# A change to a kernel

A Trainium2 kernel in Tile for eight cores. Each change is traced through the code before it is run; then its result is given, and at the end why.

## The reference

~~~python
import numpy as np
import jax
import jax.numpy as jnp
def _softmax(x, axis=-1):
    return jax.nn.softmax(x, axis=axis)
def _gelu(x):
    return jax.nn.gelu(x, approximate=True)
def _silu(x):
    return jax.nn.silu(x)
def _sigmoid(x):
    return jax.nn.sigmoid(x)
def _layernorm(x, axis=-1, eps=1e-05):
    m = jnp.mean(x, axis=axis, keepdims=True)
    v = jnp.var(x, axis=axis, keepdims=True)
    return (x - m) / jnp.sqrt(v + eps)
def _scatter_add(tgt, idx, src, axis=0):
    return tgt.at[idx].add(src)
def _segment_sum(src, seg, n):
    return jax.ops.segment_sum(src, seg, n)
kernel_name = 'mk_seq_postln_d1_jaxref_r8_5776bb'
def setup_float32(seed: int=0):
    np.random.seed(seed)
    _w = jnp.asarray
    def _L0_attn_setup():
        import jax, jax.numpy as jnp
        import numpy as np
        EMBED_DIM = 128
        VALUE_DIM = 256
        NUM_HEADS = 8
        KEY_DIM = EMBED_DIM // NUM_HEADS
        HEAD_DIM = VALUE_DIM // NUM_HEADS
        EPS = 1e-05
        B, S = (2, 256)
        def _xavier(k, shape, gain):
            a = gain * np.sqrt(6.0 / (shape[0] + shape[1]))
            return jax.random.uniform(k, shape, jnp.float32, -a, a)
        def _rel_pos(slen):
            lin = jnp.linspace(0.0, 1.0, KEY_DIM // 2)
            angle = jnp.repeat(1.0 / 10000.0 ** lin, 2)
            decay = jnp.log1p(-2.0 ** (-5.0 - jnp.arange(NUM_HEADS, dtype=jnp.float32)))
            idx = jnp.arange(slen, dtype=jnp.float32)
            sin = jnp.sin(idx[:, None] * angle[None, :])
            cos = jnp.cos(idx[:, None] * angle[None, :])
            diff = idx[:, None] - idx[None, :]
            m = jnp.where(diff[None] >= 0, jnp.exp(diff[None] * decay[:, None, None]), 0.0)
            m = m / jnp.sqrt(m.sum(-1, keepdims=True))
            return (sin, cos, m)
        def _rotate_every_two(x):
            x1 = x[..., ::2]
            x2 = x[..., 1::2]
            return jnp.stack((-x2, x1), axis=-1).reshape(x.shape)
        key = jax.random.key(0)
        ks = jax.random.split(key, 6)
        g = 2.0 ** (-2.5)
        return {'x': jax.random.normal(ks[0], (B, S, EMBED_DIM), jnp.float32), 'wq': _xavier(ks[1], (EMBED_DIM, EMBED_DIM), g), 'wk': _xavier(ks[2], (EMBED_DIM, EMBED_DIM), g), 'wv': _xavier(ks[3], (EMBED_DIM, VALUE_DIM), g), 'wg': _xavier(ks[4], (EMBED_DIM, VALUE_DIM), g), 'wo': _xavier(ks[5], (VALUE_DIM, EMBED_DIM), 1.0)}
    _L0_attn_in = _L0_attn_setup()
    def _L0_ffn_setup():
        import jax, jax.numpy as jnp
        import numpy as np
        E = 8
        H = 128
        F = 128
        K = 2
        B, T = (2, 128)
        key = jax.random.key(0)
        k1, k2, k3, k4 = jax.random.split(key, 4)
        return {'hidden_states': jax.random.normal(k1, (B, T, H), dtype=jnp.float32), 'router_weight': jax.random.normal(k2, (E, H), dtype=jnp.float32), 'gate_up_proj': jax.random.normal(k3, (E, 2 * F, H), dtype=jnp.float32), 'down_proj': jax.random.normal(k4, (E, H, F), dtype=jnp.float32)}
    _L0_ffn_in = _L0_ffn_setup()
    _d = {'L0_attn_x': _L0_attn_in['x'], 'L0_attn_wq': _L0_attn_in['wq'], 'L0_attn_wk': _L0_attn_in['wk'], 'L0_attn_wv': _L0_attn_in['wv'], 'L0_attn_wg': _L0_attn_in['wg'], 'L0_attn_wo': _L0_attn_in['wo'], 'L0_ffn_router_weight': _L0_ffn_in['router_weight'], 'L0_ffn_gate_up_proj': _L0_ffn_in['gate_up_proj'], 'L0_ffn_down_proj': _L0_ffn_in['down_proj']}
    _x0 = _d['L0_attn_x']
    _d['L0_attn_x'] = jax.random.normal(jax.random.fold_in(jax.random.key(0), 1), (8, 1024, 128), dtype=_x0.dtype)
    del _x0
    return _d
def reference_float32(L0_attn_x, L0_attn_wq, L0_attn_wk, L0_attn_wv, L0_attn_wg, L0_attn_wo, L0_ffn_router_weight, L0_ffn_gate_up_proj, L0_ffn_down_proj):
    def _L0_attn_ref(x, wq, wk, wv, wg, wo):
        import jax, jax.numpy as jnp
        import numpy as np
        EMBED_DIM = 128
        VALUE_DIM = 256
        NUM_HEADS = 8
        KEY_DIM = EMBED_DIM // NUM_HEADS
        HEAD_DIM = VALUE_DIM // NUM_HEADS
        EPS = 1e-05
        B, S = (2, 256)
        def _xavier(k, shape, gain):
            a = gain * np.sqrt(6.0 / (shape[0] + shape[1]))
            return jax.random.uniform(k, shape, jnp.float32, -a, a)
        def _rel_pos(slen):
            lin = jnp.linspace(0.0, 1.0, KEY_DIM // 2)
            angle = jnp.repeat(1.0 / 10000.0 ** lin, 2)
            decay = jnp.log1p(-2.0 ** (-5.0 - jnp.arange(NUM_HEADS, dtype=jnp.float32)))
            idx = jnp.arange(slen, dtype=jnp.float32)
            sin = jnp.sin(idx[:, None] * angle[None, :])
            cos = jnp.cos(idx[:, None] * angle[None, :])
            diff = idx[:, None] - idx[None, :]
            m = jnp.where(diff[None] >= 0, jnp.exp(diff[None] * decay[:, None, None]), 0.0)
            m = m / jnp.sqrt(m.sum(-1, keepdims=True))
            return (sin, cos, m)
        def _rotate_every_two(x):
            x1 = x[..., ::2]
            x2 = x[..., 1::2]
            return jnp.stack((-x2, x1), axis=-1).reshape(x.shape)
        b, s, _ = x.shape
        sin, cos, mask = _rel_pos(s)
        q = x @ wq
        k = x @ wk * KEY_DIM ** (-0.5)
        v = x @ wv
        g = x @ wg
        q = q.reshape(b, s, NUM_HEADS, KEY_DIM).transpose(0, 2, 1, 3)
        k = k.reshape(b, s, NUM_HEADS, KEY_DIM).transpose(0, 2, 1, 3)
        qr = q * cos + _rotate_every_two(q) * sin
        kr = k * cos + _rotate_every_two(k) * sin
        vr = v.reshape(b, s, NUM_HEADS, HEAD_DIM).transpose(0, 2, 1, 3)
        qk = jnp.einsum('bhik,bhjk->bhij', qr, kr) * mask[None]
        denom = jnp.clip(jnp.abs(jax.lax.stop_gradient(qk).sum(-1, keepdims=True)), 1.0, None)
        qk = qk / denom
        out = jnp.einsum('bhij,bhjd->bihd', qk, vr)
        out = out * jax.lax.rsqrt(jnp.mean(out * out, axis=-1, keepdims=True) + EPS)
        out = out.reshape(b, s, VALUE_DIM)
        out = jax.nn.silu(g) * out
        return out @ wo
    def _L0_ffn_ref(hidden_states, router_weight, gate_up_proj, down_proj):
        import jax, jax.numpy as jnp
        import numpy as np
        E = 8
        H = 128
        F = 128
        K = 2
        B, T = (2, 128)
        b, t, h_dim = hidden_states.shape
        h = hidden_states.reshape(-1, h_dim)
        logits = h @ router_weight.T
        probs = jax.nn.softmax(logits, axis=-1)
        top_v, top_i = jax.lax.top_k(probs, K)
        top_v = top_v / top_v.sum(axis=-1, keepdims=True)
        combine = (jax.nn.one_hot(top_i, E, dtype=top_v.dtype) * top_v[..., None]).sum(axis=1)
        combine = combine.T
        def body(acc, xs):
            gu, dp, w = xs
            gate, up = jnp.split(h @ gu.T, 2, axis=-1)
            out = jax.nn.silu(gate) * up @ dp.T
            return (acc + w[:, None] * out, None)
        acc0 = jnp.zeros_like(h)
        final, _ = jax.lax.scan(body, acc0, (gate_up_proj, down_proj, combine))
        return final.reshape(b, t, h_dim)
    x = L0_attn_x
    x = _layernorm(x + _L0_attn_ref(x, L0_attn_wq, L0_attn_wk, L0_attn_wv, L0_attn_wg, L0_attn_wo), axis=-1)
    x = _layernorm(x + _L0_ffn_ref(x, L0_ffn_router_weight, L0_ffn_gate_up_proj, L0_ffn_down_proj), axis=-1)
    return x
_drawn_inputs = setup_float32
def setup_float32(seed=0):
    import zlib
    import numpy as np
    out = dict(_drawn_inputs(seed))
    spreads = {}
    factors = {}
    for name, (base, spread) in spreads.items():
        noise = np.random.default_rng([zlib.crc32(name.encode()), seed]).standard_normal(out[name].shape)
        drawn = base * np.exp(spread * noise) if base else spread * noise
        out[name] = jnp.asarray(drawn.astype(out[name].dtype))
    for name, factor in factors.items():
        out[name] = (out[name] * factor).astype(out[name].dtype)
    return out
def setup_inputs():
    return {k: jnp.asarray(v).astype(jnp.bfloat16) for k, v in setup_float32(0).items()}
def reference(**inputs):
    out = reference_float32(**{k: v.astype(jnp.float32) for k, v in inputs.items()})
    return jax.tree.map(lambda v: v.astype(jnp.bfloat16), out)
~~~

## The kernel

This version passes the check below. Parts that the changes do not touch are left out, as marked.

~~~python
from collections import defaultdict
import ml_dtypes
import numpy as np
from concourse import bass, mybir
A = mybir.AluOpType
F = mybir.ActivationFunctionType
AX = mybir.AxisListType
bf = mybir.dt.bfloat16
f32 = mybir.dt.float32
i32 = mybir.dt.int32
u32 = mybir.dt.uint32
S, D, NH, KD, HD = 1024, 128, 8, 16, 32
NC_, G, GT = 8, 4, 256
EPS = 1e-5
def input_shard_spec():
    return {"L0_attn_x": (("core_a", "core_b", "hbm"), None, None)}
def _tables():
    lin = np.linspace(0.0, 1.0, KD // 2, dtype=np.float32)
    ang = np.repeat((1.0 / np.float32(10000.0) ** lin).astype(np.float32), 2).astype(np.float64)
    pos = np.arange(S, dtype=np.float64)
    ld = np.log1p(-(2.0 ** (-5.0 - np.arange(NH, dtype=np.float64))))
    cos, sin = np.cos(pos[:, None] * ang), np.sin(pos[:, None] * ang)
    sgn = np.where(np.arange(KD) % 2 == 0, -1.0, 1.0)
    norm = np.cumsum(np.exp(pos[:, None] * ld[None, :]), axis=0)
    qs = np.exp((pos[:, None] - S / 2) * ld) / np.sqrt(norm)
    ks = np.exp(-(pos[:, None] - S / 2) * ld) * KD**-0.5
    q = np.stack([cos[:, None, :] * qs[:, :, None], (sin * sgn)[:, None, :] * qs[:, :, None]], axis=2)
    q = q.reshape(S, 2, 128).transpose(2, 1, 0)
    k = np.stack([cos[:, None, :] * ks[:, :, None], (sin * sgn)[:, None, :] * ks[:, :, None]], axis=1)
    k = k.reshape(NC_, 128, 256).transpose(1, 0, 2)
    b = ml_dtypes.bfloat16
    return np.ascontiguousarray(q).astype(b), np.ascontiguousarray(k).astype(b)
def _consts():
    b = ml_dtypes.bfloat16
    eye = np.eye(128)
    tri = (np.arange(128)[:, None] <= np.arange(128)[None, :]).astype(np.float64)
    cen = eye - 1.0 / 128
    blk = (np.arange(128)[:, None] // 32 == np.arange(4)[None, :]).astype(np.float64)
    ones = np.ones((128, 1))
    return np.concatenate([eye, tri, cen, blk, blk / 32, ones], axis=1).astype(b)
def _sel():
    s = np.zeros((8, 10, 128))
    for h in range(8):
        s[h, h // 4, (h % 4) * 32 : (h % 4) * 32 + 32] = 1
        s[h, 2 + h] = 1
    return s.astype(ml_dtypes.bfloat16)
BA = [[68963.586, 25236.944, 7006.621, 24554.486], [37839.032, 16923.122, -1080.615, -44170.724], [36384.983, 22676.653, 19782.807, 19445.44]]
BM = [27863.216, 23139.639, 6842.299, 4783.428]
WINDOW = 0
HOT, MARGIN = 11849.736, 441.013
PREP, PREP2, PREP3 = 53920.212, 19581.169, 23484.552
ENG = {'K2_0': 'A', 'guT0': 'A', 'guT1': 'A', 'guT2': 'A', 'guT3': 'A', 'hT0': 'A', 'hT1': 'A', 'hT2': 'A', 'kr0': 'V', 'kr1': 'V', 'kr3': 'V', 'kr7': 'V', 'mine11': 'V', 'rT2': 'A', 'rT3': 'A', 'up01': 'A', 'up02': 'A', 'up10': 'A', 'up11': 'A', 'up13': 'A', 'up20': 'A', 'up30': 'A', 'up32': 'A', 'up33': 'A', 'wT1': 'A', 'wb00': 'V', 'wb01': 'V', 'wb02': 'V', 'wb20': 'V', 'wb32': 'V', 'wb33': 'V', 'xT0': 'A', 'xT1': 'A', 'xT2': 'A'}
WPE = ()
ROOT = (3,)
PARTS = [1, 1, 1, 2]
TICK, COLS, PHASE = 3413.0, 3060, 1813.0
DVE_MASK = [(2, 3), (2,), (0, 1, 2, 3), (0, 1, 2)]
POOL_W = [(0,), (3,), (3,), (0,)]
class Plan:
    CROSS = {"PE": 197, "V": 160, "A": 185, "P": 260, "D": 0}
    def __init__(self, banks):
        self.ops, self.banks = [], banks
    def op(self, eng, dur, reads, writes, fn, prio=0.0):
        pe = dur if eng == "PE" else None
        dur = pe[0] + 0.5 * pe[1] if pe else dur
        self.ops.append(dict(i=len(self.ops), e=eng, d=dur, pe=pe, r=list(reads), w=list(writes), fn=fn, p=prio, deps=set(), succ=set()))
    def solve(self):
        window = WINDOW
        ops = self.ops
        writers, readers = defaultdict(list), defaultdict(list)
        users = defaultdict(set)
        for o in ops:
            for b in o["r"]:
                o["deps"].update(writers[b])
                readers[b].append(o["i"])
            for b in o["w"]:
                o["deps"].update(readers[b])
                o["deps"].update(writers[b])
                if readers[b]:
                    writers[b], readers[b] = [], []
                writers[b].append(o["i"])
            for b in o["r"] + o["w"]:
                if b[0] == "#":
                    users[b].add(o["i"])
            o["deps"].discard(o["i"])
        for o in ops:
            for j in o["deps"]:
                ops[j]["succ"].add(o["i"])
        rank = [0.0] * len(ops)
        for o in reversed(ops):
            t = 0.0
            for j in o["succ"]:
                t = max(t, rank[j] + self.lat(o, ops[j]))
            rank[o["i"]] = t + o["d"]
        fin, free = {}, defaultdict(float)
        left = {b: set(u) for b, u in users.items()}
        held, slots = {}, [(0.0, ())] * self.banks
        ndeps = [len(o["deps"]) for o in ops]
        ready = {o["i"]: 0.0 for o in ops if not o["deps"]}
        order, ticks, last = [], defaultdict(float), {}
        while ready:
            best = {}
            for i, t in ready.items():
                o = ops[i]
                need = [b for b in o["w"] if b[0] == "#" and b not in held]
                if need:
                    if len(slots) < len(need):
                        continue
                    t = max(t, sorted(slots)[len(need) - 1][0])
                t = max(t, free[o["e"]])
                for b in o["r"] + o["w"]:
                    if b in last and last[b][0] != o["e"]:
                        t = max(t, last[b][1])
                best.setdefault(o["e"], []).append((t, i))
# ... lines 115 to 123 left out
            del ready[i]
            extra = [last[b][2] for b in o["r"] + o["w"] if b in last and last[b][0] != o["e"]]
            for b in o["w"]:
                if b[0] == "#" and b not in held:
                    held[b] = True
                    slot = min(slots)
                    slots.remove(slot)
# ... lines 131 to 133 left out
            if o["e"] == "PE":
                gap = t - free["PE"] - 60
                while free["PE"] > 0 and gap > 0:
                    n = 256 * self.cycle(ticks, t - gap)
                    if gap < n:
# ... lines 139 to 184 left out
    def cycle(self, ticks, t):
        k = int((t + PHASE) // TICK)
        if ticks[k - 1] < COLS:
            return 0.835
        return 0.42 if ticks[k - 2] < COLS else 0.52
    def lat(self, a, b):
        if a["e"] == b["e"]:
            return {"PE": 0.0, "V": 127.0, "A": 130.0, "P": 60.0}.get(a["e"], 0.0)
        return self.CROSS.get(a["e"], 0)
def ps(n):
    return 1.042 * n + 68
def fast(n):
    return 0.52 * n + 68
def act(n):
    return 0.833 * n + 52
def pool(n):
    return 2.02 * n + 106
def mm(*n):
    return (sum(28.0 for k in n if k < 64), sum(k for k in n if k >= 64), sum(n))
def kernel(tc, ins, outs):
    nc = tc.nc
    V, SC, P, T = nc.vector, nc.scalar, nc.gpsimd, nc.tensor
# ... lines 207 to 212 left out
    iota_d = nc.inline_tensor(np.tile(np.arange(8, dtype=np.float32), (128, 1)), name="iota_c")
    with (
        tc.sbuf_pool(name="one", bufs=1) as one,
        tc.tile_pool(name="dr", bufs=1, space=bass.MemoryType.DRAM) as dr,
        tc.psum_pool(name="pst", bufs=1) as pst,
        tc.psum_pool(name="ps", bufs=6) as ps_pool,
    ):
        xs = one.tile([128, NC_, 128], bf, name="xs")
        cst = one.tile([128, 393], bf, name="cst")
        sel = one.tile([8, 10, 128], bf, name="sel")
        W = one.tile([128, 512], bf, name="W")
        wg = one.tile([128, 2, 128], bf, name="wg")
        wq = one.tile([128, 128], bf, name="wq")
        qtab = one.tile([128, 2, S], bf, name="qtab")
        ktab = one.tile([128, NC_, 256], bf, name="ktab")
        gu = one.tile([128, 16, 128], bf, name="gu")
        dn = one.tile([128, 8, 128], bf, name="dn")
        wo = one.tile([128, 2, 128], bf, name="wo")
        rw = one.tile([8, 128], bf, name="rw")
        iota = one.tile([128, 8], f32, name="iota")
# ... lines 233 to 257 left out
        identt = one.tile([128, 128], bf, name="identt")
# ... lines 259 to 262 left out
        zero = one.tile([128, 512], bf, name="zero")
        V.memset(zero[:], 0.0)
        v = one.tile([128, NC_, NH, 33], bf, name="v")
        V.memset(v[:, :, :, 32:33], 1.0)
        mhalf = one.tile([128, 2], f32, name="mhalf")
        V.memset(mhalf[:], -0.5)
        warm = one.tile([128, 1], f32, name="warm")
        epst = one.tile([128, 1], f32, name="epst")
        V.memset(epst[:], EPS)
        SC.activation(warm[:], zero[:, 0:1], F.Silu)
        def sb(shape, dt, name):
            return one.tile(shape, dt, name=name)
# ... lines 275 to 281 left out
        dnTc = sb([128, 8, 128], bf, "dnTc")
        Q2 = sb([128, 2, S], bf, "Q2")
        K2 = sb([128, 2, S], bf, "K2")
        kr = sb([128, NC_, NH, 2, KD], bf, "kr")
        kprod = sb([128, NC_, 2, 128], bf, "kprod")
        sgT = sb([128, 2, S], bf, "sgT")
        sm = [[sb([128, 2, 2, 128], bf, f"sm{g}_{r}") for r in range(4)] for g in range(G)]
        stb = [sb([128, 2, 33], bf, f"stb{i}") for i in range(NC_)]
        kb = [sb([128, 2, 4], bf, f"kb{i}") for i in range(NC_)]
        hT = sb([128, S], bf, "hT")
        wdr = [dr.tile([8, GT], bf, name=f"wdr{g}") for g in range(G)]
# ... lines 293 to 295 left out
        st = pst.tile([128, 512], f32, name="st_bank")[:, 0:66].rearrange("p (t d) -> p t d", t=2)
        plan = Plan(6)
        tiles = {}
        def bank(name, shape, dt):
            if name not in tiles:
                tiles[name] = ps_pool.tile(shape, dt, name="p_" + name[1:], tag="b")
            return tiles[name]
        def move(eng, n, dst, src):
            return (fast(n), lambda: V.tensor_copy(dst(), src())) if eng == "V" else (act(n), lambda: SC.copy(dst(), src()))
        def mop(key, n, reads, writes, dst, src, pr):
            eng = ENG.get(key, "V")
            d, fn = move(eng, n, dst, src)
            plan.op(eng, d, reads, writes, fn, pr)
# ... lines 309 to 315 left out
        wp = pst.tile([128, 512], f32, name="wp")
        def fill(n):
            for _ in range(n):
                T.matmul(wp[:, 0:256], lhsT=zero[:, 0:128], rhs=zero[:, 0:256], start=True, stop=True)
        def warmup():
            fill(4)
# ... lines 322 to 332 left out
        def make_xT(g, pr):
            def tr():
                p_ = bank(f"#xT{g}", [128, 2, 128], bf)
                for c in range(2):
                    T.transpose(p_[:, c], xs[:, 2 * g + c], ident)
            op("PE", mm(128, 128), [f"xs{g}", "ident"], [f"#xT{g}"], tr, pr)
            mop(
                f"xT{g}", 256, [f"#xT{g}"], [f"xT{g}"],
                lambda: xT[:, g * GT : g * GT + GT].rearrange("p (c t) -> p c t", c=2), lambda: tiles[f"#xT{g}"][:], pr,
            )
        def prep_router():
            def a1():
                T.transpose(bank("#rw", [128, 8], bf)[:], rw[:], ident[0:8, 0:8])
            op("V", 105, ["cst"], ["cx0"], lambda: V.tensor_copy(cx[:, 0:128], cen), PREP2)
            op("PE", mm(8), ["rw", "ident"], ["#rw"], a1, PREP2)
            op("V", 75, ["#rw"], ["rwT"], lambda: V.tensor_copy(rwT[:], tiles["#rw"][:]), PREP2)
            op("PE", mm(8), ["rwT", "cst"], ["#rwc"], lambda: T.matmul(bank("#rwc", [128, 8], f32)[:], lhsT=cen, rhs=rwT[:], start=True, stop=True), PREP2)
            op("V", 77, ["#rwc"], ["cx1"], lambda: V.tensor_scalar(cx[:, 128:136], tiles["#rwc"][:], 0.5, None, A.mult), PREP2)
            op("V", 77, ["#rwc", "cx1"], ["rw_lo"], lambda: V.scalar_tensor_tensor(cx[:, 136:144], tiles["#rwc"][:], 0.5, cx[:, 128:136], A.mult, A.subtract), PREP2)
            def a2():
                for k in range(2):
                    T.transpose(bank("#woT", [128, 2, 128], bf)[:, k], wo[:, k], ident)
            op("PE", mm(128, 128), ["wo", "ident"], ["#woT"], a2, PREP2)
            op("V", fast(256), ["#woT"], ["woT"], lambda: V.tensor_copy(woT[:], tiles["#woT"][:]), PREP2)
            def a3():
                pr = bank("#wr", [128, 2, 136], f32)
                for k in range(2):
                    T.matmul(pr[:, k], lhsT=woT[:, k], rhs=cx[:, 0:136], start=True, stop=False)
                    T.matmul(pr[:, k, 128:136], lhsT=woT[:, k], rhs=cx[:, 136:144], start=False, stop=True)
            op("PE", mm(136, 136, 8, 8), ["woT", "cx0", "cx1", "rw_lo"], ["#wr"], a3, PREP2)
            op("V", ps(272), ["#wr"], ["wo_c"], lambda: V.tensor_copy(wo_c[:, :, 0:136], tiles["#wr"][:]), PREP2)
# ... lines 364 to 366 left out
        def prep_experts():
            for b in range(4):
                def tr(b=b):
                    p_ = bank(f"#ew{b}", [128, 4, 128], bf)
                    for i in range(4):
                        T.transpose(p_[:, i], gu[:, b * 4 + i], ident)
# ... lines 373 to 377 left out
            for b in range(2):
                def tr(b=b):
                    p_ = bank(f"#ed{b}", [128, 4, 128], f32)
                    for i in range(4):
                        T.matmul(p_[:, i], lhsT=dn[:, b * 4 + i], rhs=cen, start=True, stop=True)
                op("PE", mm(128, 128, 128, 128), ["dn", "cst"], [f"#ed{b}"], tr, PREP3)
                op("A", act(512), [f"#ed{b}"], [f"dnT{b}"], lambda b=b: SC.activation(dnTc[:, b * 4 : b * 4 + 4], tiles[f"#ed{b}"][:], F.Copy, scale=0.5), PREP3)
        def project(g, pr):
            gs = slice(g * GT, g * GT + GT)
            xt, half = f"xT{g}", g // 2
            for nm, w0, need in (("k", 0, ["wk", "wk2"]), ("v", 256, ["wv"])):
                def kv(nm=nm, w0=w0):
                    p1 = bank(f"#{nm}{g}", [128, 2, 256], f32)
                    for cc in range(2):
                        c = 2 * g + cc
                        T.matmul(p1[:, cc], lhsT=xT[:, c * 128 : c * 128 + 128], rhs=W[:, w0 : w0 + 256], start=True, stop=True)
                op("PE", mm(256, 256), [xt] + need, [f"#{nm}{g}"], kv, pr)
            op(
# ... lines 396 to 407 left out
            for cc in range(2):
                c = 2 * g + cc
                def dup(c=c):
                    a0, a1 = (
                        kprod[:, c, s].rearrange("p (h d) -> p h d", h=NH).unsqueeze(2).to_broadcast([128, NH, 2, KD]) for s in range(2)
                    )
                    (V if ENG.get(f"kr{c}") == "V" else P).tensor_tensor(kr[:, c], a0, a1, A.add)
                eng = ENG.get(f"kr{c}", "P")
                op(eng, pool(256) if eng == "P" else fast(256), [f"kprod{g}"], [f"kr{c}"], dup, pr)
            def qm():
                p_ = bank(f"#q{g}", [128, 2, GT], f32)
                for t in range(2):
                    T.matmul(p_[:, t], lhsT=Wq2[:, t].rearrange("p h s d -> p (h s d)"), rhs=xT[:, gs], start=True, stop=True)
            op("PE", mm(512), [xt, "Wq2"], [f"#q{g}"], qm, pr)
            op(
                "V", ps(512), [f"#q{g}", f"qtab{half}"], [f"Q2_{g}"],
                lambda: V.tensor_tensor(Q2[:, :, gs], tiles[f"#q{g}"][:], qtab[:, :, gs], A.mult), pr,
            )
            def gm():
                p_ = bank(f"#g{g}", [128, 2, GT], f32)
                for t in range(2):
                    T.matmul(p_[:, t], lhsT=wg[:, t], rhs=xT[:, gs], start=True, stop=True)
            op("PE", mm(512), [xt, "wg"], [f"#g{g}"], gm, pr)
            op("A", act(512), [f"#g{g}"], [f"sgT{g}"], lambda: SC.activation(sgT[:, :, gs], tiles[f"#g{g}"][:], F.Silu), pr)
            def kt():
                pk = bank(f"#kT{g}", [128, 2, 2, 128], bf)
                for cc in range(2):
                    for t in range(2):
                        T.transpose(pk[:, t, cc], kr[:, 2 * g + cc, 4 * t : 4 * t + 4].rearrange("p h s d -> p (h s d)"), ident)
# ... lines 437 to 441 left out
        def scores(g, pr):
            for r2 in range(2):
                def sc(r2=r2):
                    tl = [bank(f"#s{g}{r}", [128, 2, 2, 128], f32) for r in (2 * r2, 2 * r2 + 1)]
                    for cc in range(2):
                        sl = slice((2 * g + cc) * 128, (2 * g + cc) * 128 + 128)
                        for t in range(2):
                            for r, s_ in zip((2 * r2, 2 * r2 + 1), tl):
                                rows = slice(32 * r, 32 * r + 32)
                                T.matmul(
                                    s_[:, cc, t], lhsT=K2[rows, t, sl], rhs=Q2[rows, t, sl], start=True, stop=True, tile_position=(32 * r, 0)
                                )
                op(
                    "PE", (40.0, 540, 256), [f"K2_{g}", f"Q2_{g}"], [f"#s{g}{2 * r2}", f"#s{g}{2 * r2 + 1}"], sc, pr
                )
            for r in range(4):
                def views(r=r):
                    return (a[:].rearrange("p c t i -> p (c t) i") for a in (sm[g][r], tiles[f"#s{g}{r}"]))
                if r in DVE_MASK[g]:
                    def mask(views=views):
                        mv, sv = views()
                        V.tensor_tensor(mv, sv, tri.unsqueeze(1).to_broadcast([128, 4, 128]), A.mult)
                    op("V", ps(512), [f"#s{g}{r}", "cst"], [f"sm{g}{r}"], mask, pr)
                else:
                    def evac(views=views):
                        mv, sv = views()
                        SC.copy(mv, sv)
                    def tria(views=views):
                        mv, _ = views()
                        P.affine_select(
                            mv, mv, pattern=[[0, 4], [1, 128]], compare_op=A.is_ge, fill=0.0, base=0, channel_multiplier=-1
                        )
                    op("A", act(512), [f"#s{g}{r}"], [f"su{g}{r}"], evac, pr)
                    op("P", 579, [f"su{g}{r}"], [f"sm{g}{r}"], tria, pr)
            cs = [(cc, 2 * g + cc, slice((2 * g + cc) * 128, (2 * g + cc) * 128 + 128), slice(cc * 128, cc * 128 + 128)) for cc in range(2)]
            for cc, c, sl, ol in cs:
                if c == NC_ - 1:
                    continue
                def stm(c=c):
                    if c == 0:
                        T.matmul(st.rearrange("p t d -> p (t d)"), lhsT=ident, rhs=zero[:, 0:66], start=True, stop=True)
                    for t in range(2):
                        for r in range(4):
                            T.matmul(
                                st[32 * r : 32 * r + 32, t],
                                lhsT=kr[:, c, 4 * t + r].rearrange("p s d -> p (s d)"),
                                rhs=v[:, c, 4 * t + r],
                                start=False,
                                stop=True,
                                skip_group_check=True,
                                tile_position=(0, 32 * r),
                            )
                op("PE", (165.0, 0, 60), [f"kr{c}", f"v{c}", "ident"], ["st"], stm, pr)
                op("V", 133, ["st"], [f"stb{c + 1}"], lambda c=c: V.tensor_copy(stb[c + 1][:], st), pr)
                op(
                    "V", 77, ["st", "cst"], [f"kb{c + 1}"],
                    lambda c=c: V.tensor_tensor(
                        kb[c + 1][:],
                        st[:, :, 32:33].to_broadcast([128, 2, 4]),
                        blk4.unsqueeze(1).to_broadcast([128, 2, 4]),
                        A.mult,
                    ), pr,
                )
            sms = [f"sm{g}{r}" for r in range(4)]
            vs = [f"v{2 * g}", f"v{2 * g + 1}"]
            stbs = [f"stb{c}" for c in (2 * g, 2 * g + 1) if c]
            kbs = [f"kb{c}" for c in (2 * g, 2 * g + 1) if c]
            def avm():
                av = bank(f"#av{g}", [128, 2, GT], f32)
                for cc, c, sl, ol in cs:
                    for t in range(2):
                        for r in range(4):
                            rows = slice(32 * r, 32 * r + 32)
                            if c > 0:
                                T.matmul(
                                    av[rows, t, ol],
                                    lhsT=stb[c][rows, t, 0:32],
                                    rhs=Q2[rows, t, sl],
                                    start=True,
                                    stop=False,
                                    tile_position=(32 * r, 32 * r),
                                    skip_group_check=True,
                                )
                        for r in range(4):
                            T.matmul(
                                av[32 * r : 32 * r + 32, t, ol],
                                lhsT=v[:, c, 4 * t + r, 0:32],
                                rhs=sm[g][r][:, cc, t],
                                start=(c == 0),
                                stop=True,
                                tile_position=(0, 32 * r),
                                skip_group_check=True,
                            )
            op("PE", (420.0, 1024, 640), sms + vs + stbs + [f"Q2_{g}"], [f"#av{g}"], avm, pr)
            def rsm():
                stat = bank(f"#stat{g}", [128, 2, 2, NH], f32)
                T.matmul(stat[:].rearrange("p c k h -> p (c k h)"), lhsT=ident, rhs=zero[:, 0:32], start=True, stop=False)
                for cc, c, sl, ol in cs:
                    for t in range(2):
                        if c > 0:
                            T.matmul(stat[:, cc, 0, 4 * t : 4 * t + 4], lhsT=Q2[:, t, sl], rhs=kb[c][:, t], start=False, stop=False)
                        for r in range(4):
                            h = 4 * t + r
                            T.matmul(stat[:, cc, 0, h : h + 1], lhsT=sm[g][r][:, cc, t], rhs=ones, start=False, stop=False)
            op("PE", (680.0, 0, 60), sms + kbs + [f"Q2_{g}", "cst"], [f"#stat{g}"], rsm, pr)
            gs = slice(g * GT, g * GT + GT)
            sq, g1 = sb([128, 2, GT], bf, f"sq{g}"), sb([128, 2, GT], bf, f"g1{g}")
            op("A", act(512), [f"#av{g}"], [f"sq{g}"], lambda: SC.activation(sq[:], tiles[f"#av{g}"][:], F.Square), pr)
            op(
                "V", ps(512), [f"#av{g}", f"sgT{g}"], [f"g1{g}"],
                lambda: V.tensor_tensor(g1[:], tiles[f"#av{g}"][:], sgT[:, :, gs], A.mult), pr,
            )
            def ssm():
                stat = tiles[f"#stat{g}"]
                for cc in range(2):
                    for t in range(2):
                        T.matmul(
                            stat[:, cc, 1, 4 * t : 4 * t + 4],
                            lhsT=sq[:, t, cc * 128 : cc * 128 + 128],
                            rhs=blkm,
                            start=False,
                            stop=(cc == 1 and t == 1),
                        )
            op("PE", (90.0, 0, 16), [f"sq{g}", "cst"], [f"#stat{g}"], ssm, pr)
            return g1
        def attend(g, g1, pr):
            a, tt = sb([128, 2, NH], f32, f"den{g}"), sb([128, 2, NH], f32, f"tt{g}")
            y, u, rr = sb([128, 2, NH], f32, f"rs_y{g}"), sb([128, 2, NH], f32, f"rs_a{g}"), sb([128, 2, NH], bf, f"rs_r{g}")
            k = f"rs{g}"
            op("A", 66, [f"#stat{g}"], [f"den{g}"], lambda: SC.activation(a[:], tiles[f"#stat{g}"][:, :, 0], F.Square, scale=EPS**0.5), pr)
            op(
                "V", 85, [f"#stat{g}", f"den{g}"], [k],
                lambda: V.scalar_tensor_tensor(tt[:], a[:], EPS, tiles[f"#stat{g}"][:, :, 1], A.max, A.add), pr,
            )
            op("V", 77, [k], [k], lambda: V.tensor_scalar(y[:].bitcast(i32), tt[:].bitcast(i32), -0.5, float(0x5F3759DF), A.mult, A.add), pr)
            for it in range(2):
                op("V", 85, [k], [k], lambda: V.scalar_tensor_tensor(u[:], y[:], -0.5, tt[:], A.mult, A.mult), pr)
                op("V", 85, [k], [k], lambda: V.tensor_tensor(u[:], u[:], y[:], A.mult), pr)
                op(
                    "V", 85, [k], [k],
                    lambda it=it: V.scalar_tensor_tensor(rr[:] if it else y[:], u[:], 1.5, y[:], A.add, A.mult), pr,
                )
            def trr():
                p_ = bank(f"#rT{g}", [8, 2, 128], bf)
                for cc in range(2):
                    T.transpose(p_[:, cc], rr[:, cc], ident)
            rT = sb([8, 2, 128], bf, f"rT{g}")
            op("PE", mm(128, 128), [k, "ident"], [f"#rT{g}"], trr, pr)
            mop(f"rT{g}", 256, [f"#rT{g}"], [f"rT{g}"], lambda: rT[:], lambda: tiles[f"#rT{g}"][:], pr)
            def rbm():
                p_ = bank(f"#rb{g}", [128, 2, GT], f32)
                for t in range(2):
                    T.matmul(p_[:, t], lhsT=sel[:, t], rhs=rT[:].rearrange("e c t -> e (c t)"), start=True, stop=True)
            op("PE", (0.0, 512, 32), [f"rT{g}", "sel"], [f"#rb{g}"], rbm, pr)
            gT = sb([128, 2, GT], bf, f"gT{g}")
            op("V", ps(512), [f"#rb{g}", f"g1{g}"], [f"gT{g}"], lambda: V.tensor_tensor(gT[:], g1[:], tiles[f"#rb{g}"][:], A.mult), pr)
            def zm():
                pz = bank(f"#z{g}", [128, 2, 144], f32)
                for cc in range(2):
                    c = 2 * g + cc
                    lx = xT[:, c * 128 : c * 128 + 128]
                    z = pz[:, cc]
                    T.matmul(z, lhsT=lx, rhs=cx[:], start=True, stop=False)
                    for k in range(2):
                        lg = gT[:, k, cc * 128 : cc * 128 + 128]
                        T.matmul(z, lhsT=lg, rhs=wo_c[:, k], start=False, stop=(k == 1))
            op("PE", mm(*[144] * 6), [f"gT{g}", f"xT{g}", "cx0", "cx1", "rw_lo", "wo_c", "wr_lo"], [f"#z{g}"], zm, pr)
            ssz, junk = sb([128, 2], f32, f"ssz{g}"), sb([128, 2, 128], bf, f"junk{g}")
# ... lines 610 to 621 left out
            def trh():
                p_ = bank(f"#hT{g}", [128, 2, 128], bf)
                for cc in range(2):
                    T.transpose(p_[:, cc], h[:, cc], ident)
# ... lines 626 to 662 left out
            def trw():
                p_ = bank(f"#wT{g}", [8, 2, 128], bf)
                for cc in range(2):
                    T.transpose(p_[:, cc], wc[:, cc], ident)
            op("PE", mm(128, 128), [f"wc{g}", "ident"], [f"#wT{g}"], trw, pr)
            mop(f"wT{g}", 256, [f"#wT{g}"], [f"wT{g}"], lambda: wT[:], lambda: tiles[f"#wT{g}"][:], pr)
            if g in WPE:
                for e2 in range(4):
                    def wbm(e2=e2):
                        p_ = bank(f"#wb{g}{e2}", [128, 2, GT], f32)
                        for j in range(2):
                            T.matmul(p_[:, j], lhsT=sel[:, 2 + 2 * e2 + j], rhs=wT[:].rearrange("e c t -> e (c t)"), start=True, stop=True)
                    op("PE", (0.0, 512, 32), [f"wT{g}", "sel"], [f"#wb{g}{e2}"], wbm, pr)
                    if ENG.get(f"wb{g}{e2}", "A") == "A":
# ... lines 677 to 693 left out
        def ln_rstd(name, key, ss, pr):
            r = sb([128, 2], f32, "ln_r" + name)
            t = sb([128, 2], f32, "ln_t" + name)
            op("P", 152, key, ["lt" + name], lambda: P.tensor_scalar(t[:], ss[:], EPS, None, A.add), pr)
            op("P", 664, ["lt" + name, "mhalf"], ["rstd" + name], lambda: P.tensor_tensor(r[:], t[:], mhalf[:], A.pow), pr)
            return r
        def moe(g, pr):
            hs = hT[:, g * GT : g * GT + GT]
            ac, sl_, t_, us = (sb([128, 8, GT], bf, f"{n}{g}") for n in ("act", "silu", "tmul", "ups"))
            for e2 in range(4):
                es = slice(2 * e2, 2 * e2 + 2)
                for u, nm in ((0, "ga"), (1, "up")):
                    def gum(e2=e2, u=u, nm=nm):
                        p_ = bank(f"#{nm}{g}{e2}", [128, 2, GT], f32)
                        for j in range(2):
                            T.matmul(p_[:, j], lhsT=guT[:, 4 * e2 + 2 * j + u], rhs=hs, start=True, stop=True)
                    op("PE", mm(512), [f"hT{g}", f"guT{e2}"], [f"#{nm}{g}{e2}"], gum, pr)
                op("A", act(512), [f"#ga{g}{e2}"], [f"si{g}{e2}"], lambda e2=e2, es=es: SC.activation(sl_[:, es], tiles[f"#ga{g}{e2}"][:], F.Silu), pr)
                if ENG.get(f"up{g}{e2}") == "A":
                    op("A", act(512), [f"#up{g}{e2}"], [f"us{g}{e2}"], lambda e2=e2, es=es: SC.copy(us[:, es], tiles[f"#up{g}{e2}"][:]), pr)
                    op(
                        "V", fast(512), [f"si{g}{e2}", f"us{g}{e2}"], [f"tm{g}{e2}"],
                        lambda es=es: V.tensor_tensor(t_[:, es], sl_[:, es], us[:, es], A.mult), pr,
                    )
                else:
                    op(
                        "V", ps(512), [f"si{g}{e2}", f"#up{g}{e2}"], [f"tm{g}{e2}"],
                        lambda e2=e2, es=es: V.tensor_tensor(t_[:, es], sl_[:, es], tiles[f"#up{g}{e2}"][:], A.mult), pr,
                    )
                if g in WPE and ENG.get(f"wb{g}{e2}", "A") == "V":
                    op(
                        "V", ps(512), [f"tm{g}{e2}", f"#wb{g}{e2}"], [f"ac{g}{e2}"],
                        lambda e2=e2, es=es: V.tensor_tensor(ac[:, es], t_[:, es], tiles[f"#wb{g}{e2}"][:], A.mult), pr,
                    )
                    continue
                on_pool = e2 in POOL_W[g]
                op(
                    "P" if on_pool else "V", pool(512) if on_pool else fast(512), [f"tm{g}{e2}", f"wbc{g}{e2}"], [f"ac{g}{e2}"],
                    lambda es=es, on_pool=on_pool: (P if on_pool else V).tensor_tensor(ac[:, es], t_[:, es], wbc[g][:, es], A.mult), pr,
                )
            keys = [f"#y{g}{k}" for k in range(2)]
            def y0():
                for k in range(2):
                    T.matmul(bank(keys[k], [128, 128], f32)[:], lhsT=hs[:, k::2], rhs=cen, start=True, stop=False)
            def ye(e2, last):
                for e in (2 * e2, 2 * e2 + 1):
                    for k in range(2):
                        T.matmul(tiles[keys[k]][:], lhsT=ac[:, e, k::2], rhs=dnTc[:, e], start=False, stop=(last and e % 2 == 1))
            seq = [e for e in range(4) if e not in POOL_W[g]] + list(POOL_W[g])
            for n, e2 in enumerate(seq):
                op(
                    "PE", mm(*([128] * (6 if n == 0 else 4))),
                    [f"ac{g}{e2}", f"dnT{e2 // 2}", f"hT{g}", "cst"] + (keys if n else []), keys,
                    lambda e2=e2, n=n: ((y0() if n == 0 else None), ye(e2, n == 3)), pr,
                )
            ssy, junk = sb([128, 2], f32, f"ssy{g}"), sb([128, 2, 128], bf, f"junky{g}")
            if g in ROOT:
                sis = [f"si{q}{e2}" for q in range(G) for e2 in range(4)]
                op("A", 1350, sis, ["sqrt"], lambda: SC.activation(warm[:], epst[:], F.Sqrt), pr)
            for k in range(2):
                if ENG.get(f"sqy{g}{k}", "A") == "V":
                    op(
                        "V", ps(128), [keys[k]], [f"ssy{g}{k}"],
                        lambda k=k: V.tensor_tensor_reduce(junk[:, k], tiles[keys[k]][:], tiles[keys[k]][:], 1.0 / D, 0.0, A.mult, A.add, ssy[:, k : k + 1]), pr,
                    )
                else:
                    op(
                        "A", 251, [keys[k]], [f"ssy{g}{k}"],
                        lambda k=k: SC.activation(junk[:, k], tiles[keys[k]][:], F.Square, scale=D**-0.5, accum_out=ssy[:, k : k + 1]), pr,
                    )
            if g in ROOT:
                sd, r = sb([128, 2], f32, f"sd{g}"), sb([128, 2], f32, f"ln_r2_{g}")
                op("A", 190, [f"ssy{g}0", f"ssy{g}1", "sqrt"], [f"sd{g}"], lambda: SC.activation(sd[:], ssy[:], F.Sqrt, bias=epst[:]), pr)
                op("V", 71, [f"sd{g}"], [f"rstd2_{g}"], lambda: V.reciprocal(r[:], sd[:]), pr)
            else:
                r = ln_rstd(f"2_{g}", [f"ssy{g}0", f"ssy{g}1"], ssy, pr)
            for k in range(2):
                if ENG.get(f"mine{g}{k}", "VA"[k]) == "V":
                    op("V", 258, [keys[k], f"rstd2_{g}"], [f"mine{g}{k}"], lambda k=k: V.tensor_scalar(mine[g][:, k], tiles[keys[k]][:], r[:, k : k + 1], None, A.mult), pr)
                else:
                    op("A", 251, [keys[k], f"rstd2_{g}"], [f"mine{g}{k}"], lambda k=k: SC.activation(mine[g][:, k], tiles[keys[k]][:], F.Copy, scale=r[:, k : k + 1]), pr)
        ov = out.rearrange("r (g p k) d -> g p r (k d)", g=G, p=128, k=2)
        with tc.collective(replica_groups=[list(range(8))], shared_outs=[r[:] for r in recv], sems=sum(PARTS)) as cc:
            def send(g, j):
                n = 128 // PARTS[g]
                rows = slice(j * n, j * n + n)
                cc.remote_dma_broadcast_einops(
                    recv[g][rows], mine[g][rows].rearrange("p k d -> p (k d)"), remote_sem=cc.sems[sum(PARTS[:g]) + j], repeat="R p f -> S p R f"
                )
            def store(g, j):
                n = 128 // PARTS[g]
                rows = slice(j * n, j * n + n)
                cc.wait_inc(cc.sems[sum(PARTS[:g]) + j], 16, acquire=[recv[g][rows]])
                nc.sync.dma_start(out=ov[g, rows], in_=recv[g][rows])
            prep_router()
            prep_experts()
            for g in range(G):
                make_xT(g, BA[0][g] + PREP)
                project(g, BA[0][g])
                g1 = scores(g, BA[1][g])
                attend(g, g1, BA[2][g])
                pr = BM[g]
                moe(g, pr)
                for j in range(PARTS[g]):
                    k, n = f"{g}_{j}", PARTS[g]
                    op("P", 40, [f"mine{g}0", f"mine{g}1"], ["s1" + k], lambda g=g, j=j: send(g, j), pr)
                    op("Zs" + k, 300, ["s1" + k], ["s2" + k], None, pr)
                    op("D", 1456 / n, ["s2" + k], ["s3" + k], None, pr)
                    op("Zt" + k, 320, ["s3" + k], ["s4" + k], None, pr)
                    op("SP", 379, ["s4" + k], ["s5" + k], lambda g=g, j=j: store(g, j), pr)
                    op("Zu" + k, 650, ["s5" + k], ["s6" + k], None, pr)
                    op("D", 1570 / n, ["s6" + k], ["s7" + k], None, pr)
                    op("Zv" + k, 1000, ["s7" + k], ["s8" + k], None, pr)
            order = plan.solve()
            ET = mybir.EngineType
            with tc.manual_schedule(engines={ET.PE, ET.Activation, ET.DVE, ET.Pool, ET.SP}):
                for o in order:
                    fill(o["fill"])
                    if o["fn"] is not None:
                        o["fn"]()
~~~

## The check

Each version is built for the chip and then run in the instruction-level simulator with its race detector on. The run must end, and the outputs must be finite and agree with the reference within bounds. A version can fail by a data race, a semaphore race, a deadlock, NaN or inf, wrong values, a read of memory that it has not written, or a refusal by the build. The simulator fills memory that was never written with NaN and refuses most reads of bytes that still belong to an earlier tile. Tile gives a tile its slot at its first write; tiles of one tag take their slots in the order in which the code first writes them, while other ready work may be reordered; a deadlock over slots is found when the kernel is built.

## Change 1, to the kernel above

~~~diff
--- before.py
+++ after.py
@@ -51,8 +51,7 @@
 PREP, PREP2, PREP3 = 53920.212, 19581.169, 23484.552
 ENG = {'K2_0': 'A', 'guT0': 'A', 'guT1': 'A', 'guT2': 'A', 'guT3': 'A', 'hT0': 'A', 'hT1': 'A', 'hT2': 'A', 'kr0': 'V', 'kr1': 'V', 'kr3': 'V', 'kr7': 'V', 'mine11': 'V', 'rT2': 'A', 'rT3': 'A', 'up01': 'A', 'up02': 'A', 'up10': 'A', 'up11': 'A', 'up13': 'A', 'up20': 'A', 'up30': 'A', 'up32': 'A', 'up33': 'A', 'wT1': 'A', 'wb00': 'V', 'wb01': 'V', 'wb02': 'V', 'wb20': 'V', 'wb32': 'V', 'wb33': 'V', 'xT0': 'A', 'xT1': 'A', 'xT2': 'A'}
 WPE = ()
-ROOT = (3,)
-PARTS = [1, 1, 1, 2]
+LAST = 3
 TICK, COLS, PHASE = 3413.0, 3060, 1813.0
 DVE_MASK = [(2, 3), (2,), (0, 1, 2, 3), (0, 1, 2)]
 POOL_W = [(0,), (3,), (3,), (0,)]
@@ -508,20 +507,21 @@
             kbs = [f"kb{c}" for c in (2 * g, 2 * g + 1) if c]
             def avm():
                 av = bank(f"#av{g}", [128, 2, GT], f32)
-                for cc, c, sl, ol in cs:
+                for cc, c, sl, ol in cs[g == 0 :]:
                     for t in range(2):
                         for r in range(4):
                             rows = slice(32 * r, 32 * r + 32)
-                            if c > 0:
-                                T.matmul(
-                                    av[rows, t, ol],
-                                    lhsT=stb[c][rows, t, 0:32],
-                                    rhs=Q2[rows, t, sl],
-                                    start=True,
-                                    stop=False,
-                                    tile_position=(32 * r, 32 * r),
-                                    skip_group_check=True,
-                                )
+                            T.matmul(
+                                av[rows, t, ol],
+                                lhsT=stb[c][rows, t, 0:32],
+                                rhs=Q2[rows, t, sl],
+                                start=True,
+                                stop=False,
+                                tile_position=(32 * r, 32 * r),
+                                skip_group_check=True,
+                            )
+                for cc, c, sl, ol in cs:
+                    for t in range(2):
                         for r in range(4):
                             T.matmul(
                                 av[32 * r : 32 * r + 32, t, ol],
@@ -532,7 +532,7 @@
                                 tile_position=(0, 32 * r),
                                 skip_group_check=True,
                             )
-            op("PE", (420.0, 1024, 640), sms + vs + stbs + [f"Q2_{g}"], [f"#av{g}"], avm, pr)
+            op("PE", (218.0, 1024 if g else 768, 640), sms + vs + stbs + [f"Q2_{g}"], [f"#av{g}"], avm, pr)
             def rsm():
                 stat = bank(f"#stat{g}", [128, 2, 2, NH], f32)
                 T.matmul(stat[:].rearrange("p c k h -> p (c k h)"), lhsT=ident, rhs=zero[:, 0:32], start=True, stop=False)
@@ -747,7 +747,7 @@
                     lambda e2=e2, n=n: ((y0() if n == 0 else None), ye(e2, n == 3)), pr,
                 )
             ssy, junk = sb([128, 2], f32, f"ssy{g}"), sb([128, 2, 128], bf, f"junky{g}")
-            if g in ROOT:
+            if g == LAST:
                 sis = [f"si{q}{e2}" for q in range(G) for e2 in range(4)]
                 op("A", 1350, sis, ["sqrt"], lambda: SC.activation(warm[:], epst[:], F.Sqrt), pr)
             for k in range(2):
@@ -761,7 +761,7 @@
                         "A", 251, [keys[k]], [f"ssy{g}{k}"],
                         lambda k=k: SC.activation(junk[:, k], tiles[keys[k]][:], F.Square, scale=D**-0.5, accum_out=ssy[:, k : k + 1]), pr,
                     )
-            if g in ROOT:
+            if g == LAST:
                 sd, r = sb([128, 2], f32, f"sd{g}"), sb([128, 2], f32, f"ln_r2_{g}")
                 op("A", 190, [f"ssy{g}0", f"ssy{g}1", "sqrt"], [f"sd{g}"], lambda: SC.activation(sd[:], ssy[:], F.Sqrt, bias=epst[:]), pr)
                 op("V", 71, [f"sd{g}"], [f"rstd2_{g}"], lambda: V.reciprocal(r[:], sd[:]), pr)
@@ -773,6 +773,7 @@
                 else:
                     op("A", 251, [keys[k], f"rstd2_{g}"], [f"mine{g}{k}"], lambda k=k: SC.activation(mine[g][:, k], tiles[keys[k]][:], F.Copy, scale=r[:, k : k + 1]), pr)
         ov = out.rearrange("r (g p k) d -> g p r (k d)", g=G, p=128, k=2)
+        PARTS = [2 if g == LAST else 1 for g in range(G)]
         with tc.collective(replica_groups=[list(range(8))], shared_outs=[r[:] for r in recv], sems=sum(PARTS)) as cc:
             def send(g, j):
                 n = 128 // PARTS[g]
~~~

### Trace

1. The diff, in order.
   - Hunk 1: the constants `ROOT = (3,)` and `PARTS = [1, 1, 1, 2]` go, and `LAST = 3` comes in.
   - Hunk 2: in `avm`, the loop over `cs` is split. All matmuls with `lhsT=stb[c]` now come first, over `cs[g == 0 :]`. All matmuls with `lhsT=v[:, c, ...]` follow in a second loop. One PSUM bank is touched, `#av{g}`, shape `[128, 2, GT]` f32.
   - Hunk 3: the duration tuple of that op.
   - Hunks 4 and 5: `g in ROOT` becomes `g == LAST`.
   - Hunk 6: `PARTS` becomes a local of `kernel`, set before `tc.collective`.

2. Constants. Is `LAST` equivalent to `ROOT`? With G = 4, `g in (3,)` and `g == 3` agree for g = 0..3. The new `PARTS` is [1, 1, 1, 2], so `sums` of it stay at 5 and `cc.sems[sum(PARTS[:g]) + j]` gives 0, 1, 2, 3, 4 as before. `send`, `store` and the emission loop all read `PARTS` after the line that binds it. Lines 293 to 295 and a few others are left out, so whether an unseen line reads `PARTS` or `ROOT` earlier cannot be told. No printed line does.

3. Indices in the new first loop. `cs[g == 0 :]` for g = 0 is `cs[True:]`, which Python accepts as `cs[1:]`, so only c = 1 remains and `stb[0]`, never written, is not read. For g = 1 the loop takes c = 2 and 3. For g = 3 it takes c = 6 and 7. `stb[7]` is written by the V op for c = 6, since only `c == NC_ - 1` is skipped. The op's read list holds `stbs = [f"stb{c}" ... if c]`, so every producer is a dependency. Reads are covered.

4. Does the split break the tile positions? The state matmuls use `tile_position=(32 * r, 32 * r)` with operands at partitions 32r and output rows 32r to 32r+31. The value matmuls use `(0, 32 * r)` with a 128-row contraction. Row tile and column tile match the operand starts in both. Row tile r always writes quadrant r, so two state matmuls into the same quadrant come from the same row tile, also across consecutive (cc, t). No two different row tiles newly meet in one bank and quadrant among the state matmuls. Matmuls on TensorE start and complete in program order, so PSUM writes land in issue order. There is no new collision here.

5. Accumulation flags in the bank. `av` takes 2 × 256 × 4 = 2048 bytes per partition, exactly one bank. Columns for (cc, t) are t·256 + cc·128 to +127. Every state matmul has `start=True`. The value matmul has `start=(c == 0)`. The question is what the written bits are when the value matmul for a given (cc, t) arrives.

   The Trainium skill's PSUM page states that a matmul flagged as first clears the bits, not the data, over the whole 2 KiB bank for the quadrants written. A later unflagged matmul adds where the bit is set and overwrites where it is clear.

6. The old order under that rule, g = 1, quadrant 0. (cc 0, t 0): the state matmul clears the bank's bits in quadrant 0 and sets columns 0–127; then the value matmul adds there. (0, 1): the state matmul clears all bits, sets 256–383, and the value matmul adds there. Each group closes before the next clears. Data of closed groups stays. That order is right.

7. The new order, g = 1 (c = 2, 3), quadrant 0.
   - State (0,0): bits cleared, columns 0–127 written and set.
   - State (0,1): bits cleared, 256–383 set. Columns 0–127 keep data with clear bits.
   - State (1,0): bits cleared, 128–255 set.
   - State (1,1): bits cleared, 384–511 set. Only these are set now.
   - Value (0,0), `start=False`: columns 0–127 have clear bits, so the product overwrites the state term.
   - Value (0,1) and (1,0): overwritten likewise.
   - Value (1,1): bits set, so it adds.

   Quadrants 1 to 3 run the same way with r = 1..3. Three of four regions lose the `stb[c]` term. g = 2 and g = 3 are identical in flags.

8. g = 0. State (1,0) then (1,1) set 384–511 only. Value (0,0) with c = 0 has `start=True` and clears the whole quadrant's bits, and value (0,1) does so again. Then value (1,0) and (1,1) with `start=False` find clear bits and overwrite. Chunk 1 loses its state term in both halves; chunk 0 has none to lose.

9. Could something catch this earlier? `skip_group_check=True` stands on both matmuls, which by its name turns off the group check. All elements are written, so there is no unwritten read and no NaN. All writers are on PE and in order, and the readers, `sq` and `g1`, depend on `#av{g}`. No race arises.

10. Size of the error. The lost term is all earlier chunks' contribution. The decay per step is 1 − 2^(−5−h), so head 7 forgets only about 1/4096 per position. For chunk 6, heads 0 to 3 and 4 to 7 (t = 0, 1) lose 768 earlier positions. `#stat{g}` still includes `kb`, but it only supplies the denominator clamp, and the mean square comes from the wrong `sq`. The per-head normalization rescales a vector of a different direction, which then feeds the router's top-2. The change is of the order of the values themselves.

11. Hunk 3 and scheduling. The new tuple `(218.0, 1024 if g else 768, 640)` changes only the planner's durations, hence the order and fill count. Dependencies from `r` and `w` are unchanged. Parts of `solve` are left out and not guessed at. The `#` bank keys are still held through the same users.

12. Weighing. The hunks around `LAST` and `PARTS` come out equivalent in the printed lines. The split in `avm` certainly drops the inter-chunk state in most regions, on any schedule, since TensorE runs the closure in program order. The build, waits and memory reads should go through, and the outputs should be finite. The forecast is a failure at the comparison with the reference, as wrong values.

Verdict before the run: it gives wrong values (chance of passing: 3 in 100).

### Result

The version gave wrong values.

~~~text
AssertionError: relative error 1.372812e-01 > 2e-2
assert 0.13728124676298636 < 0.02
~~~

## Trying a fix

Steps 7 and 8 found this fault: in `avm` repeated `start=True` drops state terms, and the relative error 1.372812e-01 against 2e-2 is that loss. The repair opens `#av{g}` once with a zero matmul over all 512 columns, as `st` is opened, and lets every other matmul add.

~~~diff
--- before.py
+++ after.py
@@ -508,4 +508,5 @@
             def avm():
                 av = bank(f"#av{g}", [128, 2, GT], f32)
+                T.matmul(av[:].rearrange("p t i -> p (t i)"), lhsT=zero[:, 0:128], rhs=zero[:, 0:512], start=True, stop=True)
                 for cc, c, sl, ol in cs[g == 0 :]:
                     for t in range(2):
@@ -516,5 +517,5 @@
                                 lhsT=stb[c][rows, t, 0:32],
                                 rhs=Q2[rows, t, sl],
-                                start=True,
+                                start=False,
                                 stop=False,
                                 tile_position=(32 * r, 32 * r),
@@ -528,5 +529,5 @@
                                 lhsT=v[:, c, 4 * t + r, 0:32],
                                 rhs=sm[g][r][:, cc, t],
-                                start=(c == 0),
+                                start=False,
                                 stop=True,
                                 tile_position=(0, 32 * r),
~~~

The opening matmul writes zeros and sets the bits on all four quadrants and 512 columns. No later matmul in `avm` clears them, so state and value terms add, and chunk 0 adds its values onto zero. The bank count, the keys and the planner's durations stay, so the order stays. The remaining risks are the handling of the group closed by `stop=True`, which `st` already passes, and a second fault hidden behind the wrong values. Chance of passing: 93 in 100.

The patched version passed the check.

The run confirms that the opened bank and unflagged matmuls bring the result within bounds; the patched version was not run on a chip. The patch cures the fault and keeps the split of the loops. It adds one 512-column matmul per `#av{g}`, which the tuple `(218.0, 1024 if g else 768, 640)` does not count. No run tested the patch's three hunks apart.

## Why change 1 failed

The deciding rule is on the Trainium skill's PSUM page: a matmul with the first flag clears the written bits, not the data, over the whole bank in each quadrant it writes; an unflagged one adds only where the bit is set.

In the passing kernel each region's value matmul followed its state matmul before the next clear. The change puts the starts of other regions in the same bank and quadrant between the two. A chip would also give wrong numbers, without an error, by that page; not run.

The trace in hindsight. The forecast was right. Steps 5 to 8 decided it: they follow the bits through the bank and find which state terms are overwritten. Recounted, the regions agree: three of four for g = 1 to 3, two of two for g = 0, so 11 of 14 in all.

Step 10 overstates the size where it says "The change is of the order of the values themselves": the measured relative error is about a seventh at the output. Step 10's 768 positions and 1/4096 hold.

The result settles that no race, NaN or refusal came first, and the patched version's pass bears out the cause. Steps 2 and 11 name left-out lines without resting on them.

To carry over. When a loop of paired start and accumulate matmuls into one PSUM bank is split so that several groups are open at once, trace the written bits per bank and quadrant: no matmul there may carry the start flag while another group still has a matmul to add.
